# A change to a kernel

A Trainium2 kernel in raw Bass. Each change is traced through the code before it is run; then its result is given, and at the end why.

## The inputs

From the reference program:

~~~python
kernel_name = 'mk_seq_postln_d1_jaxref_r8_8e675a'
~~~

The reference program's inputs, by name, type and shape:

~~~text
L0_attn_x: float32 [4, 512, 256]
L0_attn_Wq: float32 [256, 256]
L0_attn_bq: float32 [256]
L0_attn_Wk: float32 [256, 256]
L0_attn_bk: float32 [256]
L0_attn_Wv: float32 [256, 256]
L0_attn_bv: float32 [256]
L0_attn_Wo: float32 [256, 256]
L0_attn_bo: float32 [256]
L0_ffn_w_gate: float32 [256, 8]
L0_ffn_w_gate_up: float32 [8, 256, 256]
L0_ffn_w_down: float32 [8, 128, 256]
L0_ffn_w_sh_gate_up: float32 [256, 1024]
L0_ffn_w_sh_down: float32 [512, 256]
~~~

## The kernel

This version passes the check below. Parts that the changes do not touch are left out, as marked.

~~~python
from contextlib import ExitStack
import numpy as np
import concourse.bass as bass
from concourse import mybir
F32 = mybir.dt.float32
F32R = mybir.dt.float32r
BF16 = mybir.dt.bfloat16
I32 = mybir.dt.int32
U32 = mybir.dt.uint32
ALU = mybir.AluOpType
ACT = mybir.ActivationFunctionType
AX = mybir.AxisListType
P = 128
NB, SEQ, D = 4, 512, 256
KD = D // P
NH, DH = 16, 16
HB = P // DH
NE, TOPK, IM, IS = 8, 2, 128, 512
CS = IS // P
TB = SEQ // P
T = NB * TB
TOK = NB * SEQ
NT = -(-((TOK * TOPK + NE * (P - 1)) // P) // 4) * 4
REG = TOK + P
SPARE = NE * REG
EPS_ATT, EPS_LN = 1e-6, 1e-5
AW = KD * 2 * D + KD * D + KD * D
WKV, WQ, WO = 0, KD * 2 * D, KD * 2 * D + KD * D
SH_GU = 0
SH_DN = SH_GU + KD * 2 * IS
EX = SH_DN + CS * D
EX_W = KD * 2 * IM + D
FW = EX + NE * EX_W
CHUNK = 512
NCH = FW // CHUNK
TAG = 2
HEAT = 12
DT = D + TAG
UNIT = 2
EARLY_B = 2
LAST_ACT = 1
RING = 4
WORDS = NT // RING + 1
WORD_TILES = RING + 2
NTW = (WORDS + 1) * RING
E_BITS = (NE - 1).bit_length()
C_ID, C_BLK = 0, P
C_HEAD = C_BLK + P
C_DEC = C_HEAD + HB
C_EPS = C_DEC + TB
C_IOTA = C_EPS + TB
C_TRI = C_IOTA + NE
C_TILE = C_TRI + P
C_TOK = C_TILE + NTW
C_FILL = C_TOK + T
NC_ = C_FILL + TAG
RSQRT_MAGIC = 0x5F3759DF
def build(nc, xT, x, watt, batt, bq, wffn, wgate, consts, out):
    x_scat = nc.dram_tensor("x_slots", [SPARE + P, DT], F32).ap()
    y_scat = nc.dram_tensor("y_pairs", [2 * TOK, D], F32).ap()
    ctx = ExitStack()
    with ctx:
        def sb(name, shape, dt=F32):
            return ctx.enter_context(nc.sbuf_tensor(name, shape, dt))
        def sem(name):
            return ctx.enter_context(nc.semaphore(name))
# ... lines 67 to 69 left out
        heat = sb("heat", [P, 512], BF16)
        one_f = sb("one_f", [P, P], F32R)
        b_row = sb("b_row", [P, 3 * D], F32R)
        bq_sb = sb("bq_sb", [P, KD])
        wg_sb = sb("wg_sb", [P, KD, NE])
# ... lines 75 to 78 left out
        stage = sb("stage", [P, 2, CHUNK])
        xt_raw = sb("xt_raw", [P, 2, KD, SEQ])
        xt_hi = sb("xt_hi", [P, 2, KD, SEQ], F32R)
        xt_lo = sb("xt_lo", [P, 2, KD, SEQ], F32R)
        x1 = sb("x1", [P, T, DT])
        wa_raw = x1[:, T // 2:, :].rearrange("p t d -> p (t d)")[:, 0:AW]
        k_sb = sb("k_sb", [P, TB, D])
        v_sb = sb("v_sb", [P, TB, KD, P + 1])
# ... lines 87 to 123 left out
        fill = sb("fill", [P, DT])
        sg, hf = xt_raw[:, 0], xt_raw[:, 1]
        hh_hi = xt_hi[:, :, :, :].rearrange("p a k n -> p (a k) n")
        hh_lo = xt_lo[:, :, :, :].rearrange("p a k n -> p (a k) n")
        xg = o_sb
        ey = x1_t[:, :, :].rearrange("p k (a n) -> p (k a) n", a=2)
        xe_hi, xe_lo = (o[:, 0, :].rearrange("p (a k n) -> p a k n", a=2, k=KD) for o in (ot_hi, ot_lo))
        he_hi, he_lo = (o[:, 1, 0:2 * IM].rearrange("p (a n) -> p a n", a=2) for o in (ot_hi, ot_lo))
        eg = q_t[:, 0, 0:2 * IM].rearrange("p (a n) -> p a n", a=2)
        eh = q_t[:, 1, 0:2 * IM].rearrange("p (a n) -> p a n", a=2)
        def homes(o):
            return o.rearrange("p (n i j d) -> p n i j d", n=1, i=UNIT, j=TOPK, d=D)
        free = [homes(k_sb[:, :, :].rearrange("p t d -> p (t d)")),
                homes(v_sb[:, :, :, :].rearrange("p t k n -> p (t k n)")[:, 0:TB * D]),
                homes(stage[:, :, :].rearrange("p a n -> p (a n)")),
                homes(x1_t[:, :, :].rearrange("p k n -> p (k n)")),
                homes(q_t[:, :, :].rearrange("p k n -> p (k n)")),
                homes(o_sb[:, :, :].rearrange("p t d -> p (t d)")[:, 0:TB * D])]
        n_pair = len(free)
        pair = [free[n % n_pair][:, 0] for n in range(T // UNIT)]
        ident = cst[:, C_ID:C_ID + P]
        blk = cst[:, C_BLK:C_BLK + P]
        headm = cst[:, C_HEAD:C_HEAD + HB]
        bank = [ctx.enter_context(nc.psum_tensor(f"bank{i}", [P, 512], F32)) for i in range(8)]
        lg_bank = bank[7][:, 0:TB * NE]
        def shared_sum(t):
            return bank[5 + t // 2][:, (t % 2) * D:(t % 2 + 1) * D]
        def x1t_bank(b, m):
            return bank[(4, 6)[m]] if b == NB - 1 else bank[2 + m]
        names = """
            heat_ready b_cleared ones_ready bf_ready bias_in bias_ready cst_in small_in
            watt_in0 watt_in0b watt_in1 watt_in2 kvw_split qw_split ow_split
            xt_half_in xt_in0 xt_in1 xhi_half_out xlo_half_out xhi_ready xlo_ready
            res_in0 res_in1 res_in2 res_in3 stage_in0 stage_in1 wf_split fill_made spare_in
            kv_mm kv_out q_mm q_out kvp_mm kvm_out num_mm o_out ot_mm ot_hi_out ot_lo_out
            y_mm r_out st_out mom_out nw_out nw_last_out x1_out
            x1t_mm x1f_out x1hi_out x1lo_out lg_mm lg_out
            hot_out gap_out exp_out wtop_out tags_out rank_mm base_out slots_out te_out rows_out pads_out pads_in
            scattered0 scattered1 scattered2 scattered3
            sgu_mm sg_out sh_out shh_out shl_out sdn_mm sres_out
            dst_out xt_e_mm xe_hi_out xe_lo_out egu_mm eg_out eh_out
            eht_mm he_hi_out he_lo_out ey_mm ey_out
            wy_out add_out acc_out bn_out ln_out ln_last_out fin_out fin_last_out stored
            dve_chain pool_chain""".split()
        S = {n: sem(n) for n in names}
        xg_in = [sem(f"xg_in{u}") for u in range(RING)]
        ey_st = [sem(f"ey_st{u}") for u in range(RING)]
        pair_in = [sem(f"pair_in{n}") for n in range(T // UNIT)]
        xt_in = [S["xt_in0"], S["xt_in1"]]
        stage_in = [S["stage_in0"], S["stage_in1"]]
        def rstd(v, link, h, fused):
            va, y, t, m = (nw[:, h, n, :] for n in range(4))
            link(v.tensor_scalar(va, mv[:, h, :, 1], EPS_LN, None, ALU.add))
            link(v.tensor_scalar(y.bitcast(I32), va.bitcast(I32), -0.5, float(RSQRT_MAGIC), ALU.mult, ALU.add))
            for _ in range(3):
                if fused:
                    link(v.scalar_tensor_tensor(t, y, -0.5, y, ALU.mult, ALU.mult))
                    link(v.tensor_tensor(t, t, va, ALU.mult))
                    link(v.scalar_tensor_tensor(y, t, 1.5, y, ALU.add, ALU.mult))
                else:
                    link(v.tensor_tensor(t, y, y, ALU.mult))
                    link(v.tensor_tensor(t, t, va, ALU.mult))
# ... lines 186 to 193 left out
        def _(sp):
            def load_xt(b):
                sp.dma_start(xt_raw[:, b % 2], xT[b].rearrange("p (k n) -> p k n", k=KD)).then_inc(xt_in[b % 2], 16)
            def load_res(b):
                sp.dma_start(x1[:, b * TB:(b + 1) * TB, 0:D], x[b].rearrange("(t p) d -> p t d", p=P)
                             ).then_inc(S[f"res_in{b}"], 16)
            for k in range(KD):
                w = slice(WKV + k * 2 * D, WKV + (k + 1) * 2 * D)
                sp.dma_start(wa_raw[:, w], watt[:, w]).then_inc(S["watt_in0" if k == 0 else "watt_in0b"], 16)
            sp.dma_start(cst[:, :], consts).then_inc(S["cst_in"], 16)
            sp.dma_start(wa_raw[:, WQ:WO], watt[:, WQ:WO]).then_inc(S["watt_in1"], 16)
            sp.dma_start(bq_sb[:, :], bq).then_inc(S["small_in"], 16)
            sp.dma_start(wg_sb[:, :, :], wgate).then_inc(S["small_in"], 16)
            load_xt(1)
            sp.dma_start(wa_raw[:, WO:AW], watt[:, WO:AW]).then_inc(S["watt_in2"], 16)
            load_res(0)
            load_res(1)
            def load_chunk(i):
                if i >= 2:
                    sp.wait_ge(S["wf_split"], 2 * (i - 1))
                sp.dma_start(stage[:, i % 2, :], wffn[:, i * CHUNK:(i + 1) * CHUNK]).then_inc(stage_in[i % 2], 16)
            for i in range(NCH):
                if i == 3:
                    sp.wait_ge(S["fill_made"], 1)
                    sp.dma_start(x_scat[SPARE:SPARE + P, :], fill[:, :]).then_inc(S["spare_in"], 16)
                if i == 6:
                    sp.wait_ge(S["ow_split"], 2)
                    sp.wait_ge(S["kv_mm"], TB // 2)
                    load_res(2)
                    load_res(3)
                if i in (2, 6):
                    b = 2 if i == 2 else 3
                    sp.wait_ge(S["xhi_ready"], b - 1)
                    sp.wait_ge(S["xlo_ready"], b - 1)
                    sp.wait_ge(S["kv_mm"], TB // 2)
                    load_xt(b)
                load_chunk(i)
            sp.wait_ge(S["pads_out"], 1)
            for e in range(NE):
                pad = sp.value_load(pad_row[0:1, e:e + 1], min_val=0, max_val=SPARE - P)
                sp.dma_start(x_scat[bass.ds(pad, P), :], fill[:, :]).then_inc(S["pads_in"], 16)
            for b in range(NB):
                sp.wait_ge(S[f"scattered{b}"], 16 * TOPK * TB)
            sp.wait_ge(S["pads_in"], 16 * NE)
            sp.wait_ge(S["spare_in"], 16)
            sp.wait_ge(S["rows_out"], 1)
            def load_tile(j, u):
                if j >= RING:
                    sp.wait_ge(S["xe_lo_out"], j - RING + 1)
                row = sp.value_load(row_i[0:1, RING - 1 + j:RING + j], min_val=0, max_val=SPARE)
                sp.dma_start(xg[:, u, :], x_scat[bass.ds(row, P), :]).then_inc(xg_in[u], 16)
            for j in range(NT):
                load_tile(j, j % RING)
            for u in range(RING):
                sp.wait_ge(ey_st[u], 16 * (NT // RING))
            for n in range(T // UNIT):
                if n >= n_pair:
                    sp.wait_ge(S["acc_out"], UNIT * (n - n_pair + 1))
                rows = slice(2 * n * UNIT * P, 2 * (n + 1) * UNIT * P)
                sp.dma_start(pair[n].rearrange("p i j d -> p i (j d)"),
                             y_scat[rows, :].rearrange("(i p j) d -> p i (j d)", p=P, j=TOPK)).then_inc(pair_in[n], 16)
            for n in range(T // UNIT):
                done = (n + 1) * UNIT - (T - TB)
                if done <= 0:
                    sp.wait_ge(S["fin_out"], (n + 1) * UNIT)
                else:
                    sp.wait_ge(S["fin_last_out"], min(done, TB - LAST_ACT))
                    if done > TB - LAST_ACT:
                        sp.wait_ge(S["fin_out"], T - TB + done - (TB - LAST_ACT))
                b, t = divmod(n * UNIT, TB)
                sp.dma_start(out[b].rearrange("(t p) d -> p t d", p=P)[:, t:t + UNIT, :],
                             x1[:, n * UNIT:(n + 1) * UNIT, 0:D]).then_inc(S["stored"], 16)
            sp.wait_ge(S["stored"], 16 * (T // UNIT))
        @block.tensor
        def _(pe):
            mm = nc.tensor.matmul
            def split3(o, w_hi, w_lo, m_hi, m_lo, start, stop, **more):
                mm(o, w_hi, m_hi, start=start, stop=False, **more)
                mm(o, w_hi, m_lo, start=False, stop=False, **more)
                return mm(o, w_lo, m_hi, start=False, stop=stop, **more)
            def proj_kv(b, t):
                i = b * TB + t
                if t == 0 and b >= 1:
                    pe.wait_ge(S["xhi_ready"], b + 1)
                    pe.wait_ge(S["xlo_ready"], b + 1)
                if i >= 2:
                    pe.wait_ge(S["kv_out"], i - 1)
                o = bank[t % 2][:, :]
                for k in range(KD):
                    c = slice(t * P, (t + 1) * P)
                    w = slice(WKV + k * 2 * D, WKV + (k + 1) * 2 * D)
                    split3(o, xt_hi[:, b % 2, k, c], xt_lo[:, b % 2, k, c], wa_hi[:, w], wa_lo[:, w], k == 0, False)
                mm(o, one_f[:, :], b_row[:, 0:2 * D], start=False, stop=True).then_inc(S["kv_mm"], 1)
            def proj_q(b, ms=range(KD)):
                if b == 0:
                    pe.wait_ge(S["qw_split"], 2)
                for m in ms:
                    if b >= 1:
                        pe.wait_ge(S["q_out"], KD * (b - 1) + m + 1)
                    if b >= 3:
                        pe.wait_ge(S["x1f_out"], KD * (b - 3) + m + 1)
                    o = bank[2 + m][:, :]
                    for k in range(KD):
                        w = slice(WQ + k * D + m * P, WQ + k * D + (m + 1) * P)
                        last = split3(o, wa_hi[:, w], wa_lo[:, w], xt_hi[:, b % 2, k, :], xt_lo[:, b % 2, k, :],
                                      k == 0, k == KD - 1)
                    last.then_inc(S["q_mm"], 1)
            def k_t_v(b):
                pe.wait_ge(S["kv_out"], TB * (b + 1))
                if b >= 1:
                    pe.wait_ge(S["ot_hi_out"], KD * (b - 1) + 1)
                    pe.wait_ge(S["ot_lo_out"], KD * (b - 1) + 1)
                for m in range(KD):
                    o = bank[4][:, m * (P + 1):(m + 1) * (P + 1)]
                    for t in range(TB):
                        last = mm(o, k_sb[:, t, m * P:(m + 1) * P], v_sb[:, t, m, :],
                                  start=(t == 0), stop=(t == TB - 1))
                last.then_inc(S["kvp_mm"], 1)
            def attend(b, ts):
                pe.wait_ge(S["kvm_out"], b + 1)
                pe.wait_ge(S["q_out"], KD * (b + 1))
                for t in ts:
# ... lines 316 to 320 left out
                    for m in range(KD):
                        last = mm(o[:, m * (P + HB):(m + 1) * (P + HB)], q_t[:, m, t * P:(t + 1) * P], kvm[:, m, :],
                                  start=True, stop=True)
                    last.then_inc(S["num_mm"], 1)
            def o_transposed(b):
# ... lines 326 to 336 left out
            def proj_o(b):
# ... lines 338 to 341 left out
                for t in range(TB):
                    if t >= 2:
                        pe.wait_ge(S["r_out"], TB * b + t - 1)
                    o = bank[5 + t % 2][:, 0:D]
                    mm(o, one_f[:, :], b_row[:, 2 * D:3 * D], start=True, stop=False)
                    for k in range(KD):
                        c = slice(t * P, (t + 1) * P)
                        w = slice(WO + k * D, WO + (k + 1) * D)
                        last = split3(o, ot_hi[:, k, c], ot_lo[:, k, c], wa_hi[:, w], wa_lo[:, w], False, k == KD - 1)
                    last.then_inc(S["y_mm"], 1)
            def x1_transposed(b):
                pe.wait_ge(S["x1_out"], TB * (b + 1))
                if b < NB - 2:
                    pe.wait_ge(S["q_out"], KD * (b + 3))
                for t in range(TB):
                    for m in range(KD):
                        last = nc.tensor.transpose(x1t_bank(b, m)[:, t * P:(t + 1) * P],
                                                   x1[:, b * TB + t, m * P:(m + 1) * P], ident)
                last.then_inc(S["x1t_mm"], 1)
            def router(b):
                pe.wait_ge(S["x1f_out"], KD * (b + 1))
                pe.wait_ge(S["ot_lo_out"], KD * min(b + 2, NB))
                if b >= 1:
                    pe.wait_ge(S["lg_out"], b)
                for t in range(TB):
                    for k in range(KD):
                        last = mm(lg_bank[:, t * NE:(t + 1) * NE], x1_t[:, k, t * P:(t + 1) * P], wg_sb[:, k, :],
                                  start=(k == 0), stop=(k == KD - 1))
                last.then_inc(S["lg_mm"], 1)
            def ranks(b):
                pe.wait_ge(S["hot_out"], b + 1)
                if b >= 2:
                    pe.wait_ge(S["r_out"], T)
                    pe.wait_ge(S["base_out"], b)
                o = bank[4 if b < 2 else 5][:, 0:(TB + 1) * NE]
                h = hot_m[:, b * TB * NE:(b + 1) * TB * NE]
                mm(o[:, 0:TB * NE], tri[:, :], h, start=True, stop=False, skip_group_check=True)
                for s in range(1, TB + 1):
                    last = mm(o[:, s * NE:], ones[:, :], h[:, 0:(TB + 1 - s) * NE], start=False, stop=(s == TB),
                              skip_group_check=True)
                last.then_inc(S["rank_mm"], 1)
            def shared_gu(b, c, part=None):
# ... lines 384 to 387 left out
                if i >= 2:
                    pe.wait_ge(S["sh_out"], i - 1)
                for g in range(2) if part is None else (part,):
                    o = bank[2 * (i % 2) + g][:, :]
                    for k in range(KD):
                        w = slice(SH_GU + k * 2 * IS + g * IS + c * P, SH_GU + k * 2 * IS + g * IS + (c + 1) * P)
                        last = split3(o, wf_hi[:, w], wf_lo[:, w], x1t_hi[:, b, k, :], x1t_lo[:, b, k, :],
                                      k == 0, k == KD - 1)
                if part != 0:
                    last.then_inc(S["sgu_mm"], 1)
            def shared_dn(b):
                pe.wait_ge(S["shh_out"], CS * (b + 1))
                pe.wait_ge(S["shl_out"], CS * (b + 1))
                for t in range(TB):
                    if b >= 1:
                        pe.wait_ge(S["sres_out"], TB * (b - 1) + 2 * (t // 2) + 2)
                    o = shared_sum(t)
                    for c in range(CS):
                        w = slice(SH_DN + c * D, SH_DN + (c + 1) * D)
                        n = slice(t * P, (t + 1) * P)
                        last = split3(o, hh_hi[:, c, n], hh_lo[:, c, n], wf_hi[:, w], wf_lo[:, w],
                                      c == 0, c == CS - 1)
                    if t % 2:
                        last.then_inc(S["sdn_mm"], 1)
            def first_kv():
                pe.wait_ge(S["xt_half_in"], 16)
                for k in range(KD):
                    pe.wait_ge(S["watt_in0" if k == 0 else "watt_in0b"], 16)
                    for t in range(TB // 2):
                        mm(bank[t][:, :], xt_raw[:, 0, k, t * P:(t + 1) * P],
                           wa_raw[:, WKV + k * 2 * D:WKV + (k + 1) * 2 * D], start=(k == 0), stop=False)
                pe.wait_ge(S["ones_ready"], 2)
                pe.wait_ge(S["bias_ready"], 1)
                for t in range(TB // 2):
                    mm(bank[t][:, :], one_f[:, :], b_row[:, 0:2 * D], start=False, stop=True).then_inc(S["kv_mm"], 1)
            pe.wait_ge(S["heat_ready"], 1)
            for _ in range(HEAT):
                mm(bank[7][:, :], heat[:, 0:P], heat[:, :], start=True, stop=True)
            first_kv()
            pe.wait_ge(S["xhi_ready"], 1)
            pe.wait_ge(S["xlo_ready"], 1)
            pe.wait_ge(S["kvw_split"], KD)
            proj_kv(0, 2)
            proj_kv(0, 3)
            proj_q(0)
            pe.wait_ge(S["bf_ready"], 1)
            pe.wait_ge(S["cst_in"], 16)
            pe.wait_ge(S["small_in"], 32)
            for b in range(NB):
                more = b + 1 < NB
                k_t_v(b)
                if more:
                    proj_kv(b + 1, 0)
                    proj_kv(b + 1, 1)
                    attend(b, range(0, 2))
                    if b >= 2:
                        ranks(b - 2)
                    proj_kv(b + 1, 2)
                    proj_kv(b + 1, 3)
                    attend(b, range(2, TB))
                    proj_q(b + 1, [0])
                    if b == 0:
                        o_transposed(b)
                        proj_q(b + 1, [1])
                    else:
                        proj_q(b + 1, [1])
                        o_transposed(b)
                        x1_transposed(b - 1)
                    proj_o(b)
                else:
                    pe.wait_ge(S["kv_out"], T)
                    pe.wait_ge(S["wf_split"], 2 * (EX // CHUNK))
                    shared_gu(0, 0, part=0)
# ... lines 461 to 491 left out
            def e_transposed(j, u, rounds):
                pe.wait_ge(xg_in[u], 16 * rounds)
                o = bank[(4, 7)[u % 2]]
                for k in range(KD):
                    last = nc.tensor.transpose(o[:, k * P:(k + 1) * P], xg[:, u, k * P:(k + 1) * P], ident)
                last.then_inc(S["xt_e_mm"], 1)
            def experts_of(q):
                word = pe.value_load(te_i[0:1, bass.ds(q, 1)], min_val=0, max_val=(1 << (E_BITS * WORD_TILES)) - 1)
                return [(word >> (E_BITS * n)) & (NE - 1) for n in range(WORD_TILES)]
            ex_hi, ex_lo = (o[:, EX:].rearrange("p (e n) -> p e n", e=NE) for o in (wf_hi, wf_lo))
            def e_gate_up(j, u, e):
                pe.wait_ge(S["xe_lo_out"], j + 1)
                o = bank[u % 2][:, 0:2 * IM]
                for k in range(KD):
                    n = slice(k * 2 * IM, (k + 1) * 2 * IM)
                    last = split3(o, xe_hi[:, u % 2, k, :], xe_lo[:, u % 2, k, :], ex_hi[:, bass.ds(e, 1), n],
                                  ex_lo[:, bass.ds(e, 1), n], k == 0, k == KD - 1)
                last.then_inc(S["egu_mm"], 1)
            def e_h_transposed(j, u):
                pe.wait_ge(S["eh_out"], j + 1)
                nc.tensor.transpose(bank[2 + u % 2][:, 0:P], eh[:, u % 2, :], ident).then_inc(S["eht_mm"], 1)
            def e_down(j, u, e):
                pe.wait_ge(S["he_lo_out"], j + 1)
                split3(bank[5 + u % 2][:, 0:D], he_hi[:, u % 2, :], he_lo[:, u % 2, :],
                       ex_hi[:, bass.ds(e, 1), KD * 2 * IM:], ex_lo[:, bass.ds(e, 1), KD * 2 * IM:],
                       True, True).then_inc(S["ey_mm"], 1)
            pe.wait_ge(S["te_out"], 1)
            pe.wait_ge(S["wf_split"], 2 * NCH)
# ... lines 520 to 557 left out
                shared_dn(b)
        @block.scalar
        def _(act):
            copy, activation = nc.scalar.copy, nc.scalar.activation
            HS = SEQ // 2
            def load_half(h, into):
                act.dma_start(xt_raw[:, 0, :, h * HS:(h + 1) * HS],
                              xT[0].rearrange("p (k n) -> p k n", k=KD)[:, :, h * HS:(h + 1) * HS]).then_inc(into, 16)
            load_half(0, S["xt_half_in"])
            act.wait_ge(S["b_cleared"], 2)
            act.dma_start(b_raw[0:1, :], batt).then_inc(S["bias_in"], 16)
            act.dma_start(b_raw[32:33, :], batt).then_inc(S["bias_in"], 16)
            load_half(1, xt_in[0])
            copy(warm[:, 1:2], warm[:, 0:1])
            def split_x_hi(b):
                act.wait_ge(xt_in[b % 2], 16 * (b // 2 + 1))
                if b >= 2:
                    act.wait_ge(S["q_mm"], KD * (b - 1))
                for k in range(KD):
                    last = copy(xt_hi[:, b % 2, k, :], xt_raw[:, b % 2, k, :])
                last.then_inc(S["xhi_ready"], 1)
            def kv_out(b, t):
                act.wait_ge(S["kv_mm"], b * TB + t + 1)
                if b >= 1 and t == 0:
                    act.wait_ge(S["kvp_mm"], b)
                o = bank[t % 2]
                activation(k_sb[:, t, :], o[:, 0:D], ACT.Relu, scale=cst[:, C_DEC + t:C_DEC + t + 1])
                copy(v_sb[:, t, :, 0:P], o[:, D:2 * D].rearrange("p (k n) -> p k n", k=KD)).then_inc(S["kv_out"], 1)
            def q_out(b, ms=range(KD)):
                for m in ms:
                    act.wait_ge(S["q_mm"], KD * b + m + 1)
                    if b >= 1:
                        act.wait_ge(S["num_mm"], TB * b)
                    activation(q_t[:, m, :], bank[2 + m][:, :], ACT.Relu, bias=bq_sb[:, m:m + 1]).then_inc(S["q_out"], 1)
            def ot_hi_out(b):
                act.wait_ge(S["ot_mm"], b + 1)
                if b >= 1:
                    act.wait_ge(S["y_mm"], TB * b)
                for m in range(KD):
                    copy(ot_hi[:, m, :], bank[(4, 7)[m]][:, :]).then_inc(S["ot_hi_out"], 1)
            def x1_apply(b):
                if b == NB - 1:
                    act.wait_ge(S["nw_last_out"], 1)
                else:
                    act.wait_ge(S["nw_out"], b + 1)
                for t in range(TB):
                    r = x1[:, b * TB + t, 0:D]
                    activation(r, r, ACT.Identity, scale=nw[:, b, 1, t:t + 1], bias=nw[:, b, 3, t:t + 1]
                               ).then_inc(S["x1_out"], 1)
            def x1f_out(b):
                act.wait_ge(S["x1t_mm"], b + 1)
                if b >= 1:
                    act.wait_ge(S["lg_mm"], b)
                    act.wait_ge(S["x1lo_out"], KD * b)
                for m in range(KD):
                    copy(x1_t[:, m, :], x1t_bank(b, m)[:, :]).then_inc(S["x1f_out"], 1)
                act.wait_ge(S["x1f_out"], KD * (b + 1))
                for m in range(KD):
                    copy(x1t_hi[:, b, m, :], x1_t[:, m, :]).then_inc(S["x1hi_out"], 1)
            def shared_sg(b, c):
                i = b * CS + c
                act.wait_ge(S["sgu_mm"], i + 1)
                if i >= 2:
                    act.wait_ge(S["sh_out"], i - 1)
                activation(sg[:, i % 2, :], bank[2 * (i % 2)][:, :], ACT.Silu).then_inc(S["sg_out"], 1)
            def shared_hh(b, c):
                i = b * CS + c
                act.wait_ge(S["sh_out"], i + 1)
                if c == 0 and b >= 1:
                    act.wait_ge(S["sdn_mm"], 2 * b)
                copy(hh_hi[:, c, :], hf[:, i % 2, :]).then_inc(S["shh_out"], 1)
            for h, (loaded, done) in enumerate(((S["xt_half_in"], S["xhi_half_out"]), (xt_in[0], S["xhi_ready"]))):
                n = slice(h * SEQ // 2, (h + 1) * SEQ // 2)
                act.wait_ge(loaded, 16)
                copy(xt_hi[:, 0, :, n], xt_raw[:, 0, :, n]).then_inc(done, 1)
            act.wait_ge(S["cst_in"], 16)
            for t in range(TB):
                kv_out(0, t)
            split_x_hi(1)
            act.wait_ge(S["small_in"], 32)
            q_out(0)
            for b in range(NB - 1):
                for t in range(TB):
                    kv_out(b + 1, t)
                if b >= 1:
                    x1_apply(b - 1)
                if b + 2 < NB:
                    split_x_hi(b + 2)
                if b == 0:
                    q_out(b + 1, [0])
                    ot_hi_out(b)
                    q_out(b + 1, [1])
                else:
                    q_out(b + 1)
                    ot_hi_out(b)
                if b >= 1:
                    x1f_out(b - 1)
            x1_apply(NB - 2)
            act.wait_ge(S["q_mm"], KD * NB)
            act.wait_ge(S["xlo_ready"], NB)
            shared_sg(0, 0)
            x1f_out(NB - 2)
            ot_hi_out(NB - 1)
            shared_sg(0, 1)
            shared_hh(0, 0)
            shared_hh(0, 1)
            shared_sg(0, 2)
            x1_apply(NB - 1)
            x1f_out(NB - 1)
            shared_hh(0, 2)
            shared_sg(0, 3)
            shared_hh(0, 3)
            shared_sg(1, 0)
            shared_sg(1, 1)
            for b in range(1, EARLY_B):
                if b >= 2:
                    shared_sg(b, 0)
                    shared_sg(b, 1)
                shared_hh(b, 0)
                shared_hh(b, 1)
                for c in (2, 3):
                    shared_sg(b, c)
                    shared_hh(b, c)
            act.wait_ge(S["gap_out"], 1)
            activation(wtmp[:, 1, :], wtmp[:, 0, :], ACT.Exp).then_inc(S["exp_out"], 1)
            def e_x_hi(j, u):
                act.wait_ge(S["xt_e_mm"], j + 1)
                copy(xe_hi[:, u % 2, :, :], bank[(4, 7)[u % 2]][:, 0:KD * P].rearrange("p (k n) -> p k n", k=KD)
                     ).then_inc(S["xe_hi_out"], 1)
            def e_silu(j, u):
                act.wait_ge(S["egu_mm"], j + 1)
                activation(eg[:, u % 2, :], bank[u % 2][:, 0:IM], ACT.Silu).then_inc(S["eg_out"], 1)
            def e_h_hi(j, u):
                act.wait_ge(S["eht_mm"], j + 1)
                copy(he_hi[:, u % 2, :], bank[2 + u % 2][:, 0:P]).then_inc(S["he_hi_out"], 1)
            def e_y(j, u, rounds):
                act.wait_ge(S["ey_mm"], j + 1)
                if rounds is not None:
                    act.wait_ge(ey_st[u], 16 * rounds)
                copy(ey[:, u, :], bank[5 + u % 2][:, 0:D]).then_inc(S["ey_out"], 1)
# ... lines 698 to 731 left out
            def apply_norm(b, t):
                if b == NB - 1:
                    act.wait_ge(S["ln_last_out"], 1)
                else:
                    act.wait_ge(S["ln_out"], b // 2 + 1)
                r = x1[:, b * TB + t, 0:D]
                activation(r, r, ACT.Identity, scale=nw[:, b, 1, t:t + 1], bias=nw[:, b, 3, t:t + 1]
                           ).then_inc(S["fin_out"], 1)
            def weigh_second(n):
                act.wait_ge(pair_in[n], 16)
                act.wait_ge(S["wtop_out"], 1)
                for i in range(n * UNIT, (n + 1) * UNIT):
                    y = pair[n][:, i % UNIT, 1, :]
                    activation(y, y, ACT.Identity, scale=w_top[:, 1, i:i + 1]).then_inc(S["wy_out"], 1)
# ... lines 746 to 773 left out
        def _(dve):
            v = nc.vector
            chain = [0]
            def link(*instructions):
                for ins in instructions:
                    chain[0] += 1
                    ins.then_inc(S["dve_chain"], 1)
                dve.wait_ge(S["dve_chain"], chain[0])
            def split_w(at, n):
                raw = wa_raw[:, at:at + n]
                link(v.tensor_copy(wa_hi[:, at:at + n], raw))
                return v.tensor_tensor(wa_lo[:, at:at + n], raw, wa_hi[:, at:at + n].bitcast(F32), ALU.subtract)
            v.memset(heat[:, :], 0.0).then_inc(S["heat_ready"], 1)
            v.memset(warm[:, :], 0.0).then_inc(S["b_cleared"], 1)
            v.memset(b_raw[:, :], 0.0).then_inc(S["b_cleared"], 1)
            v.memset(v_sb[:, :, :, P:P + 1], 1.0)
            link(v.memset(one_f[:, :].bitcast(F32), 0.0))
            link(v.memset(one_f[0:1, :].bitcast(F32), 1.0))
            v.memset(one_f[32:33, :].bitcast(F32), 1.0).then_inc(S["ones_ready"], 1)
            v.memset(ones[:, :], 1.0).then_inc(S["ones_ready"], 1)
            def split_first_x_lo(h, made, done):
                dve.wait_ge(made, 1)
                n = slice(h * SEQ // 2, (h + 1) * SEQ // 2)
                v.tensor_tensor(xt_lo[:, 0, :, n], xt_raw[:, 0, :, n], xt_hi[:, 0, :, n].bitcast(F32), ALU.subtract
                                ).then_inc(done, 1)
            dve.wait_ge(S["bias_in"], 32)
            link(v.tensor_copy(b_row[:, :], b_raw[:, :]))
            v.tensor_tensor(b_row[32:33, :], b_raw[32:33, :], b_row[32:33, :].bitcast(F32), ALU.subtract
                            ).then_inc(S["bias_ready"], 1)
            dve.wait_ge(S["watt_in0"], 16)
            split_w(WKV, 2 * D).then_inc(S["kvw_split"], 1)
            split_first_x_lo(0, S["xhi_half_out"], S["xlo_half_out"])
            dve.wait_ge(S["watt_in0b"], 16)
            split_w(WKV + 2 * D, 2 * D).then_inc(S["kvw_split"], 1)
            split_first_x_lo(1, S["xhi_ready"], S["xlo_ready"])
            dve.wait_ge(S["watt_in1"], 16)
            for k in range(KD):
                split_w(WQ + k * D, D).then_inc(S["qw_split"], 1)
            dve.wait_ge(S["watt_in2"], 16)
            for k in range(KD):
                split_w(WO + k * D, D).then_inc(S["ow_split"], 1)
            dve.wait_ge(S["cst_in"], 16)
            v.tensor_copy(tri[:, :], cst[:, C_TRI:C_TRI + P]).then_inc(S["bf_ready"], 1)
            v.memset(cnt[:, 1, :], 1.0)
            link(v.tensor_scalar(base[:, 0, :], cst[:, C_IOTA:C_IOTA + NE], float(REG), None, ALU.mult))
            def kvm_out(b):
                dve.wait_ge(S["kvp_mm"], b + 1)
                if b >= 1:
                    dve.wait_ge(S["num_mm"], TB * b)
                for m in range(KD):
                    o = bank[4][:, m * (P + 1):(m + 1) * (P + 1)]
                    v.tensor_tensor(kvm[:, m, 0:P], o[:, 0:P], blk, ALU.mult)
                    last = v.tensor_scalar(kvm[:, m, P:P + HB], headm, o[:, P:P + 1], None, ALU.mult)
                last.then_inc(S["kvm_out"], 1)
            def o_out(b, t):
                dve.wait_ge(S["num_mm"], TB * b + t + 1)
                o = bank[5 + t % 2][:, 0:KD * (P + HB)].rearrange("p (k n) -> p k n", k=KD)
                zt = z[:, t % 2]
                link(v.tensor_scalar(zt, o[:, :, P:P + HB], cst[:, C_EPS + t:C_EPS + t + 1], None, ALU.add))
                link(v.reciprocal(zt, zt))
                if t == 0 and b >= 1:
                    dve.wait_ge(S["ot_mm"], b)
                for m in range(KD):
                    last = v.tensor_tensor(
# ... lines 838 to 841 left out
            def ot_lo_out(b):
                if b >= 1:
                    dve.wait_ge(S["y_mm"], TB * b)
                for m in range(KD):
                    dve.wait_ge(S["ot_hi_out"], KD * b + m + 1)
                    v.tensor_tensor(ot_lo[:, m, :], bank[(4, 7)[m]][:, :], ot_hi[:, m, :].bitcast(F32),
                                    ALU.subtract).then_inc(S["ot_lo_out"], 1)
            def moments(b):
                dve.wait_ge(S[f"res_in{b}"], 16)
                def stats(t):
                    dve.wait_ge(S["r_out"], TB * b + t + 1)
                    v.bn_stats(stat[:, t, :], x1[:, b * TB + t, 0:D]).then_inc(S["st_out"], 1)
                for t in range(TB):
                    dve.wait_ge(S["y_mm"], TB * b + t + 1)
                    r = x1[:, b * TB + t, 0:D]
                    v.tensor_tensor(r, bank[5 + t % 2][:, 0:D], r, ALU.add).then_inc(S["r_out"], 1)
                    if t >= 1:
                        stats(t - 1)
                stats(TB - 1)
                dve.wait_ge(S["st_out"], TB * (b + 1))
                for t in range(TB):
                    v.bn_aggr(mv[:, b, t, :], stat[:, t, :]).then_inc(S["mom_out"], 1)
            def x1_norm(b):
                dve.wait_ge(S["mom_out"], TB * (b + 1))
                rstd(v, link, slice(b, b + 1), fused=True).then_inc(S["nw_last_out" if b == NB - 1 else "nw_out"], 1)
            def top_two(b):
                dve.wait_ge(S["lg_mm"], b + 1)
# ... lines 869 to 886 left out
            def shared_h(b, c):
                i = b * CS + c
                dve.wait_ge(S["sg_out"], i + 1)
                if i >= 2:
                    dve.wait_ge(S["shh_out"], i - 1)
                    dve.wait_ge(S["shl_out"], i - 1)
                v.tensor_tensor(hf[:, i % 2, :], bank[2 * (i % 2) + 1][:, :], sg[:, i % 2, :], ALU.mult
                                ).then_inc(S["sh_out"], 1)
            def shared_lo(b, c):
                i = b * CS + c
                dve.wait_ge(S["shh_out"], i + 1)
                v.tensor_tensor(hh_lo[:, c, :], hf[:, i % 2, :], hh_hi[:, c, :].bitcast(F32), ALU.subtract
                                ).then_inc(S["shl_out"], 1)
# ... lines 900 to 910 left out
            def gap():
                v.tensor_tensor(wtmp[:, 0, :], top_v[:, :, 1], top_v[:, :, 0], ALU.subtract).then_inc(S["gap_out"], 1)
            def slots(b):
                dve.wait_ge(S["rank_mm"], b + 1)
                o = bank[4 if b < 2 else 5]
                ts, es = slice(b * TB, (b + 1) * TB), slice(b * TB * NE, (b + 1) * TB * NE)
                v.tensor_tensor(base[:, b + 1, :], o[:, TB * NE:(TB + 1) * NE], base[:, b, :], ALU.add)
                ins = v.tensor_tensor(pos[:, es].rearrange("p (t e) -> p t e", t=TB),
                                      o[:, 0:TB * NE].rearrange("p (t e) -> p t e", t=TB),
                                      base[:, b, :].unsqueeze(1).broadcast_to([P, TB, NE]), ALU.add)
                ins.then_inc(S["base_out"], 1)
                dve.wait_ge(S["base_out"], b + 1)
                link(v.tensor_tensor(hot[:, :, es], hot[:, :, es], pos[:, es].unsqueeze(1).broadcast_to([P, TOPK, TB * NE]),
                                     ALU.mult))
                link(v.tensor_reduce(slot_f[:, :, ts], hot[:, :, es].rearrange("p j (t e) -> p j t e", e=NE), AX.X, ALU.add))
                v.tensor_copy(slot[:, :, ts], slot_f[:, :, ts]).then_inc(S["slots_out"], 1)
            def tile_experts():
# ... lines 928 to 946 left out
                def column(n):
                    return te_f[0:1, :].rearrange("p (q w) -> p q w", w=RING)[:, n // RING:n // RING + WORDS, n % RING]
                link(v.tensor_copy(te_w[:, :], column(WORD_TILES - 1)))
                for n in reversed(range(WORD_TILES - 1)):
                    word = te_w if n else te_i
                    ins = v.scalar_tensor_tensor(word[:, :], te_w[:, :], float(1 << E_BITS), column(n), ALU.mult, ALU.add)
                    if n:
                        link(ins)
                ins.then_inc(S["te_out"], 1)
            def weights():
                dve.wait_ge(S["exp_out"], 1)
                link(v.tensor_scalar(wtmp[:, 2, :], wtmp[:, 1, :], 1.0, None, ALU.add))
                link(v.reciprocal(w_top[:, 0, :], wtmp[:, 2, :]))
                v.tensor_tensor(w_top[:, 1, :], wtmp[:, 1, :], w_top[:, 0, :], ALU.mult).then_inc(S["wtop_out"], 1)
                dve.wait_ge(S["wtop_out"], 1)
            for b in range(NB - 1):
                kvm_out(b)
                if b >= 2:
                    top_two(b - 2)
                for t in range(TB):
                    o_out(b, t)
                    if b >= 1 and t == 1:
                        x1_norm(b - 1)
                    if b >= 2 and t == 2:
                        slots(b - 2)
                ot_lo_out(b)
                moments(b)
            b = NB - 1
            x1_norm(b - 1)
            kvm_out(b)
            top_two(b - 2)
            for t in range(TB):
                o_out(b, t)
                if t == 1:
                    slots(b - 2)
            dve.wait_ge(S["xhi_ready"], NB)
            dve.wait_ge(S["q_mm"], KD * NB)
            dve.wait_ge(S["xlo_ready"], NB)
            shared_h(0, 0)
            ot_lo_out(b)
            moments(b)
            x1_norm(b)
            shared_h(0, 1)
            top_two(b - 1)
            shared_lo(0, 0)
            shared_lo(0, 1)
            slots(b - 1)
            shared_h(0, 2)
            top_two(b)
            shared_h(0, 3)
            slots(b)
            gap()
            shared_lo(0, 2)
            shared_lo(0, 3)
            shared_h(1, 0)
            tile_experts()
            shared_h(1, 1)
            for b in range(1, EARLY_B):
                if b >= 2:
                    shared_h(b, 0)
                    shared_h(b, 1)
                shared_lo(b, 0)
                shared_lo(b, 1)
# ... lines 1010 to 1015 left out
            def e_x_lo(j, u):
                dve.wait_ge(S["xe_hi_out"], j + 1)
                v.scalar_tensor_tensor(dst[:, bass.ds(j, 1)], xg[:, u, D + 1:DT], te_f[:, bass.ds(j + (RING - 1), 1)],
                                       xg[:, u, D:D + 1], ALU.not_equal, ALU.add).then_inc(S["dst_out"], 1)
                v.tensor_tensor(xe_lo[:, u % 2, :, :],
                                bank[(4, 7)[u % 2]][:, 0:KD * P].rearrange("p (k n) -> p k n", k=KD),
                                xe_hi[:, u % 2, :, :].bitcast(F32), ALU.subtract).then_inc(S["xe_lo_out"], 1)
            def e_h(j, u):
                dve.wait_ge(S["eg_out"], j + 1)
                v.tensor_tensor(eh[:, u % 2, :], bank[u % 2][:, IM:2 * IM], eg[:, u % 2, :], ALU.mult
                                ).then_inc(S["eh_out"], 1)
            def e_h_lo(j, u):
                dve.wait_ge(S["he_hi_out"], j + 1)
                v.tensor_tensor(he_lo[:, u % 2, :], bank[2 + u % 2][:, 0:P], he_hi[:, u % 2, :].bitcast(F32),
                                ALU.subtract).then_inc(S["he_lo_out"], 1)
# ... lines 1031 to 1048 left out
            def combine(i):
                b = i // TB
                dve.wait_ge(S["add_out"], i + 1)
                r = x1[:, i, 0:D]
                v.scalar_tensor_tensor(r, pair[i // UNIT][:, i % UNIT, 0, :], w_top[:, 0, i:i + 1], r, ALU.mult, ALU.add
                                       ).then_inc(S["acc_out"], 1)
            def last_moments(b):
                for t in range(TB):
                    dve.wait_ge(S["acc_out"], b * TB + t + 1)
                    dve.wait_ge(S["sres_out"], b * TB + t + 1)
                    last = v.bn_stats(stat[:, t, :], x1[:, b * TB + t, 0:D])
                link(last)
                for t in range(TB):
                    v.bn_aggr(mv[:, b, t, :], stat[:, t, :]).then_inc(S["bn_out"], 1)
            def apply_norm(b, t):
                r = x1[:, b * TB + t, 0:D]
                v.tensor_scalar(r, r, nw[:, b, 1, t:t + 1], nw[:, b, 3, t:t + 1], ALU.mult, ALU.add
                                ).then_inc(S["fin_last_out"], 1)
# ... lines 1067 to 1092 left out
            dve.wait_ge(S["bn_out"], T)
            rstd(v, link, slice(NB - 1, NB), fused=True).then_inc(S["ln_last_out"], 1)
            dve.wait_ge(S["ln_last_out"], 1)
            for t in range(TB - LAST_ACT):
                apply_norm(NB - 1, t)
        @block.gpsimd
        def _(pool):
# ... lines 1100 to 1106 left out
            def link(ins):
                chain[0] += 1
                ins.then_inc(S["pool_chain"], 1)
                pool.wait_ge(S["pool_chain"], chain[0])
            def split_x_lo(b):
                pool.wait_ge(S["xhi_ready"], b + 1)
                for k in range(KD):
                    last = g.tensor_tensor(xt_lo[:, b % 2, k, :], xt_raw[:, b % 2, k, :],
                                           xt_hi[:, b % 2, k, :].bitcast(F32), ALU.subtract)
                last.then_inc(S["xlo_ready"], 1)
            def split_chunk(i):
                pool.wait_ge(stage_in[i % 2], 16 * (i // 2 + 1))
                c = slice(i * CHUNK, (i + 1) * CHUNK)
                g.tensor_copy(wf_hi[:, c], stage[:, i % 2, :]).then_inc(S["wf_split"], 1)
                pool.wait_ge(S["wf_split"], 2 * i + 1)
                g.tensor_tensor(wf_lo[:, c], stage[:, i % 2, :], wf_hi[:, c].bitcast(F32), ALU.subtract
                                ).then_inc(S["wf_split"], 1)
            def x1_lo(b):
                pool.wait_ge(S["x1hi_out"], KD * (b + 1))
                for m in range(KD):
                    g.tensor_tensor(x1t_lo[:, b, m, :], x1_t[:, m, :], x1t_hi[:, b, m, :].bitcast(F32),
                                    ALU.subtract).then_inc(S["x1lo_out"], 1)
# ... lines 1129 to 1140 left out
            for b in range(NB - 1):
                for n in range(per):
                    if b == 2 and n == 4:
                        scatter(0)
                        x1_lo(b - 1)
                    split_chunk(done)
                    done += 1
                    if n == 1 and b + 2 < NB:
                        split_x_lo(b + 2)
                    if n == 3 and b == 1:
                        x1_lo(b - 1)
            x1_lo(NB - 2)
# ... lines 1153 to 1156 left out
            def send(j, u):
                pool.wait_ge(S["ey_out"], j + 1)
                pool.wait_ge(S["dst_out"], j + 1)
                pool.indirect_dma_start(out=y_scat, out_offset=bass.IndirectOffsetOnAxis(ap=dst[:, j:j + 1], axis=0),
                                        in_=ey[:, u, :], in_offset=None,
                                        bounds_check=2 * TOK - 1, oob_is_err=False).then_inc(ey_st[u], 16)
            for j in range(NT):
                send(j, j % RING)
            def add_second(i):
                pool.wait_ge(S["wy_out"], i + 1)
                b = i // TB
                if b < EARLY_B:
                    pool.wait_ge(S["sres_out"], i + 1)
                g.tensor_tensor(x1[:, i, 0:D], pair[i // UNIT][:, i % UNIT, 1, :], x1[:, i, 0:D], ALU.add
                                ).then_inc(S["add_out"], 1)
            for i in range(T):
                add_second(i)
            pool.wait_ge(S["bn_out"], 2 * TB)
            rstd(g, link, slice(0, 2), fused=False).then_inc(S["ln_out"], 1)
            pool.wait_ge(S["bn_out"], 3 * TB)
            rstd(g, link, slice(2, 3), fused=False).then_inc(S["ln_out"], 1)
def constants():
    p = np.arange(P)
# ... lines 1180 to 1192 left out
def rows(w):
    return w.reshape(-1, P, w.shape[-1]).transpose(1, 0, 2).reshape(P, -1)
def kernel(**inputs):
# ... lines 1196 to 1212 left out
    arrays = {n: np.ascontiguousarray(v) for n, v in arrays.items()}
    nc = bacc.Bacc("TRN2", target_bir_lowering=False, num_devices=1)
    aps = [nc.dram_tensor(f"in_{n}", v.shape, mybir.dt.from_np(v.dtype), kind="ExternalInput").ap()
           for n, v in arrays.items()]
    out = nc.dram_tensor("out_0", [NB, SEQ, D], F32, kind="ExternalOutput").ap()
# ... lines 1218 to 1221 left out
~~~

## The check

Each version is built for the chip and then run in the instruction-level simulator with its race detector on. The run must end, and the outputs must be finite and agree with the reference within bounds. A version can fail by a data race, a semaphore race, a deadlock, NaN or inf, wrong values, a read of memory that it has not written, or a refusal by the build. The simulator fills memory that was never written with NaN and refuses most reads of bytes that still belong to an earlier tile.

## Change 1, to the kernel above

~~~diff
--- before.py
+++ after.py
@@ -148,12 +148,13 @@
         lg_bank = bank[7][:, 0:TB * NE]
         def shared_sum(t):
             return bank[5 + t // 2][:, (t % 2) * D:(t % 2 + 1) * D]
+        first_bank = [bank[n] for n in (0, 1, 4, 5)]
         def x1t_bank(b, m):
             return bank[(4, 6)[m]] if b == NB - 1 else bank[2 + m]
         names = """
             heat_ready b_cleared ones_ready bf_ready bias_in bias_ready cst_in small_in
             watt_in0 watt_in0b watt_in1 watt_in2 kvw_split qw_split ow_split
-            xt_half_in xt_in0 xt_in1 xhi_half_out xlo_half_out xhi_ready xlo_ready
+            xt_half_in xt_in0 xt_in1 xhi_half_out xlo_half_out xhi_ready xlo_first xlo_ready
             res_in0 res_in1 res_in2 res_in3 stage_in0 stage_in1 wf_split fill_made spare_in
             kv_mm kv_out q_mm q_out kvp_mm kvm_out num_mm o_out ot_mm ot_hi_out ot_lo_out
             y_mm r_out st_out mom_out nw_out nw_last_out x1_out
@@ -218,14 +219,17 @@
                     sp.dma_start(x_scat[SPARE:SPARE + P, :], fill[:, :]).then_inc(S["spare_in"], 16)
                 if i == 6:
                     sp.wait_ge(S["ow_split"], 2)
-                    sp.wait_ge(S["kv_mm"], TB // 2)
+                    sp.wait_ge(S["kv_mm"], TB)
                     load_res(2)
                     load_res(3)
                 if i in (2, 6):
                     b = 2 if i == 2 else 3
                     sp.wait_ge(S["xhi_ready"], b - 1)
-                    sp.wait_ge(S["xlo_ready"], b - 1)
-                    sp.wait_ge(S["kv_mm"], TB // 2)
+                    if b == 2:
+                        sp.wait_ge(S["xlo_first"], 1)
+                    else:
+                        sp.wait_ge(S["xlo_ready"], 1)
+                    sp.wait_ge(S["kv_mm"], TB)
                     load_xt(b)
                 load_chunk(i)
             sp.wait_ge(S["pads_out"], 1)
@@ -273,11 +277,12 @@
                 return mm(o, w_lo, m_hi, start=False, stop=stop, **more)
             def proj_kv(b, t):
                 i = b * TB + t
-                if t == 0 and b >= 1:
+                if t == 0:
                     pe.wait_ge(S["xhi_ready"], b + 1)
-                    pe.wait_ge(S["xlo_ready"], b + 1)
-                if i >= 2:
-                    pe.wait_ge(S["kv_out"], i - 1)
+                    pe.wait_ge(S["xlo_ready"], b)
+                    if b == 1:
+                        pe.wait_ge(S["kvw_split"], KD)
+                pe.wait_ge(S["kv_out"], i - 1)
                 o = bank[t % 2][:, :]
                 for k in range(KD):
                     c = slice(t * P, (t + 1) * P)
@@ -410,25 +415,34 @@
                     if t % 2:
                         last.then_inc(S["sdn_mm"], 1)
             def first_kv():
+                def product(t, k):
+                    mm(first_bank[t][:, :], xt_raw[:, 0, k, t * P:(t + 1) * P],
+                       wa_raw[:, WKV + k * 2 * D:WKV + (k + 1) * 2 * D], start=(k == 0), stop=False)
+                def bias(t):
+                    mm(first_bank[t][:, :], one_f[:, :], b_row[:, 0:2 * D], start=False, stop=True
+                       ).then_inc(S["kv_mm"], 1)
                 pe.wait_ge(S["xt_half_in"], 16)
                 for k in range(KD):
                     pe.wait_ge(S["watt_in0" if k == 0 else "watt_in0b"], 16)
                     for t in range(TB // 2):
-                        mm(bank[t][:, :], xt_raw[:, 0, k, t * P:(t + 1) * P],
-                           wa_raw[:, WKV + k * 2 * D:WKV + (k + 1) * 2 * D], start=(k == 0), stop=False)
+                        product(t, k)
+                pe.wait_ge(xt_in[0], 16)
+                for k in range(KD):
+                    product(TB // 2, k)
                 pe.wait_ge(S["ones_ready"], 2)
                 pe.wait_ge(S["bias_ready"], 1)
-                for t in range(TB // 2):
-                    mm(bank[t][:, :], one_f[:, :], b_row[:, 0:2 * D], start=False, stop=True).then_inc(S["kv_mm"], 1)
+                for t in range(TB // 2 + 1):
+                    bias(t)
+                for k in range(KD):
+                    product(TB - 1, k)
+                bias(TB - 1)
             pe.wait_ge(S["heat_ready"], 1)
             for _ in range(HEAT):
                 mm(bank[7][:, :], heat[:, 0:P], heat[:, :], start=True, stop=True)
             first_kv()
             pe.wait_ge(S["xhi_ready"], 1)
-            pe.wait_ge(S["xlo_ready"], 1)
-            pe.wait_ge(S["kvw_split"], KD)
-            proj_kv(0, 2)
-            proj_kv(0, 3)
+            pe.wait_ge(S["xlo_half_out"], 1)
+            pe.wait_ge(S["xlo_first"], 1)
             proj_q(0)
             pe.wait_ge(S["bf_ready"], 1)
             pe.wait_ge(S["cst_in"], 16)
@@ -580,7 +594,7 @@
                 act.wait_ge(S["kv_mm"], b * TB + t + 1)
                 if b >= 1 and t == 0:
                     act.wait_ge(S["kvp_mm"], b)
-                o = bank[t % 2]
+                o = first_bank[t] if b == 0 else bank[t % 2]
                 activation(k_sb[:, t, :], o[:, 0:D], ACT.Relu, scale=cst[:, C_DEC + t:C_DEC + t + 1])
                 copy(v_sb[:, t, :, 0:P], o[:, D:2 * D].rearrange("p (k n) -> p k n", k=KD)).then_inc(S["kv_out"], 1)
             def q_out(b, ms=range(KD)):
@@ -631,9 +645,11 @@
                 act.wait_ge(loaded, 16)
                 copy(xt_hi[:, 0, :, n], xt_raw[:, 0, :, n]).then_inc(done, 1)
             act.wait_ge(S["cst_in"], 16)
-            for t in range(TB):
-                kv_out(0, t)
+            kv_out(0, 0)
+            kv_out(0, 1)
             split_x_hi(1)
+            kv_out(0, 2)
+            kv_out(0, 3)
             act.wait_ge(S["small_in"], 32)
             q_out(0)
             for b in range(NB - 1):
@@ -654,7 +670,7 @@
                     x1f_out(b - 1)
             x1_apply(NB - 2)
             act.wait_ge(S["q_mm"], KD * NB)
-            act.wait_ge(S["xlo_ready"], NB)
+            act.wait_ge(S["xlo_ready"], NB - 1)
             shared_sg(0, 0)
             x1f_out(NB - 2)
             ot_hi_out(NB - 1)
@@ -796,19 +812,19 @@
                 n = slice(h * SEQ // 2, (h + 1) * SEQ // 2)
                 v.tensor_tensor(xt_lo[:, 0, :, n], xt_raw[:, 0, :, n], xt_hi[:, 0, :, n].bitcast(F32), ALU.subtract
                                 ).then_inc(done, 1)
+            split_first_x_lo(0, S["xhi_half_out"], S["xlo_half_out"])
             dve.wait_ge(S["bias_in"], 32)
             link(v.tensor_copy(b_row[:, :], b_raw[:, :]))
             v.tensor_tensor(b_row[32:33, :], b_raw[32:33, :], b_row[32:33, :].bitcast(F32), ALU.subtract
                             ).then_inc(S["bias_ready"], 1)
-            dve.wait_ge(S["watt_in0"], 16)
-            split_w(WKV, 2 * D).then_inc(S["kvw_split"], 1)
-            split_first_x_lo(0, S["xhi_half_out"], S["xlo_half_out"])
-            dve.wait_ge(S["watt_in0b"], 16)
-            split_w(WKV + 2 * D, 2 * D).then_inc(S["kvw_split"], 1)
-            split_first_x_lo(1, S["xhi_ready"], S["xlo_ready"])
             dve.wait_ge(S["watt_in1"], 16)
             for k in range(KD):
                 split_w(WQ + k * D, D).then_inc(S["qw_split"], 1)
+            split_first_x_lo(1, S["xhi_ready"], S["xlo_first"])
+            dve.wait_ge(S["watt_in0"], 16)
+            split_w(WKV, 2 * D).then_inc(S["kvw_split"], 1)
+            dve.wait_ge(S["watt_in0b"], 16)
+            split_w(WKV + 2 * D, 2 * D).then_inc(S["kvw_split"], 1)
             dve.wait_ge(S["watt_in2"], 16)
             for k in range(KD):
                 split_w(WO + k * D, D).then_inc(S["ow_split"], 1)
@@ -981,7 +997,7 @@
                     slots(b - 2)
             dve.wait_ge(S["xhi_ready"], NB)
             dve.wait_ge(S["q_mm"], KD * NB)
-            dve.wait_ge(S["xlo_ready"], NB)
+            dve.wait_ge(S["xlo_ready"], NB - 1)
             shared_h(0, 0)
             ot_lo_out(b)
             moments(b)
~~~

### Trace

1. The diff, hunk by hunk.
 - `first_bank` names banks 0, 1, 4, 5; a new semaphore `xlo_first` is added.
 - SP: the waits before `load_res(2)`, `load_res(3)` and `load_xt(2)`, `load_xt(3)` become `kv_mm` 4 (from 2); `xlo_first` 1 for b=2; `xlo_ready` 1 for b=3.
 - PE `proj_kv`: now only for b>=1, with `xlo_ready` b and `kvw_split` 2 at b==1.
 - PE `first_kv`: all four tiles of batch 0 from `xt_raw` and `wa_raw`. Then waits on `xhi_ready`, `xlo_half_out`, `xlo_first` before `proj_q(0)`.
 - ACT: `kv_out(0, t)` reads `first_bank[t]`; `split_x_hi(1)` moves between tiles 1 and 2; one wait becomes `xlo_ready` 3.
 - DVE: the first low half moves ahead of the bias; WQ splits precede WKV splits; the second low half signals `xlo_first`; a late wait becomes `xlo_ready` 3.

2. Count of `xlo_ready`. Formerly DVE gave the first increment and Pool the rest. Now only `split_x_lo(b)` on Pool gives them: b=1 makes 1, b=2 makes 2, b=3 makes 3. The call for b=1 lies in left-out Pool lines; the printed calls are `split_x_lo(b + 2)` for b=0 and 1. Before the change, `proj_kv(1, 0)` waited for 2 with one increment from DVE, and `load_xt(3)` also needed 2 before batch 3 could exist, so the call is there. New waits: SP 1 before `load_xt(3)`, `proj_kv(1,0)` 1, `proj_kv(2,0)` 2, `proj_kv(3,0)` 3, ACT and DVE 3. The maximum is 3, so every printed wait is reachable. An unseen wait for 4 cannot be judged.

3. Does PE read the second half of `xt_raw[:, 0]` before it lands? Tile 2 is columns 256 to 383, tile 3 is 384 to 511. `pe.wait_ge(xt_in[0], 16)` stands before `product(TB // 2, k)`, and `load_half(1, xt_in[0])` is the first increment. Can another increment meet that wait? `load_xt(2)` also posts on `xt_in[0]`, but SP first waits `kv_mm` 4, reached only by `bias(TB - 1)`, after PE passed the wait. ACT's own wait of 16 is likewise ahead of `xhi_ready` 1, for which SP waits before `load_xt(2)`. The value 16 is thus unambiguous.

4. `load_xt(2)` overwriting `xt_raw[:, 0]`. Readers: the two ACT copies (the second posts `xhi_ready`), the two DVE subtractions (the second posts `xlo_first`), and eight fp32 products. The PSUM page of the Trainium skill calls ScalarE and VectorE queues strict FIFO, and the matmuls complete in program order, so the later signal covers the earlier reader on each engine. On DVE there are also several `link` waits between the two subtractions. `kv_mm` 4 covers tile 3, the last product. The old value of 2 would not have; the hunk raises it.

5. `load_res(2)` and `load_res(3)` overwrite `wa_raw`, which is `x1[:, 8:]`. Its readers are PE's products on WKV (`kv_mm` 4) and DVE's six splits. WKV is now split between WQ and WO, still ahead of the `ow_split` pair on DVE. `ow_split` 2 therefore follows every DVE reader.

6. `load_xt(3)` overwrites `xt_raw[:, 1]`. It waits `xhi_ready` 2, posted by `split_x_hi(1)`, and `xlo_ready` 1, posted by `split_x_lo(1)`. Those are exactly the two readers of batch 1. `split_x_hi(1)` waits `xt_in[1]` 16, and the second DMA on that semaphore is behind `xhi_ready` 2.

7. PSUM. Heat uses bank 7. `first_kv` opens groups in banks 0, 1, 4, 5, one group each, so no `start` clears another group's bits. ACT reads bank 4 after `kv_mm` 3 while PE fills bank 5, then banks 2 and 3 for `proj_q(0)`: no shared bank. Next writer of bank 4: `k_t_v(0)` behind `kv_out` 4, which ACT posts after reading banks 4 and 5. Bank 5 is next written by `attend` (body partly left out), later on PE than that wait. DVE touches bank 4 only after `kvp_mm` 1.

8. Banks 0 and 1 at b=1. `proj_kv(1,0)` has i=4 and waits `kv_out` 3: tile 0's reader of bank 0 is done. `proj_kv(1,1)` waits 4. `proj_kv(1,2)`, i=6, waits 5: `kv_out(1,0)` has read bank 0. At the end, i=15 waits 14, covering `kv_out(3,1)`. The omitted `if i >= 2` matters only for i<2, which no longer occurs. `kv_mm` reaches 4 in `first_kv`, then 5 to 16, in step with ACT's `b * TB + t + 1`.

9. Operands of `proj_q(0)`. Does `xhi_ready` 1 cover both halves of `xt_hi`? DVE waited `xhi_half_out` before posting `xlo_half_out`, which PE waits on, and `xhi_ready` covers the second. `xlo_half_out` and `xlo_first` cover both halves of `xt_lo`; `qw_split` 2 covers WQ. The removed `kvw_split` wait went with `proj_kv(0, 2)` and reappears at `proj_kv(1, 0)`, the first reader of `wa_hi` at WKV. Both its DVE splits are linked copies followed by the signalled subtraction.

10. Reuse of `xt_hi[:, 0]` and `xt_lo[:, 0]`. `split_x_hi(2)` waits `q_mm` 2, and `proj_q(0)` is now the only PE reader. It also waits `xt_in[0]` 32, whose DMA was behind `xlo_first`, so DVE's reads of `xt_hi` are done. Pool's `split_x_lo(2)` waits `xhi_ready` 3 and inherits both orders.

11. Could the reordering lock? SP issues WKV, constants, WQ, batch 1 and WO with no wait. ACT's loads need only `b_cleared` 2, posted by the opening DVE memsets. DVE's first moved subtraction waits `xhi_half_out`, which needs only the first half's load and ACT's copy. Then `bias_in`, `watt_in1`, `xhi_ready` 1, `watt_in0`, `watt_in0b`, `watt_in2`: none depends on PE. PE's `bias(0)` needs `ones_ready` and `bias_ready`, both therefore reachable. ACT's `split_x_hi(1)` before `kv_out(0, 2)` waits a DMA SP issued before its first wait. SP's stop at i=2 needs `kv_mm` 4, and nothing in `first_kv` needs chunks. No cycle arises.

12. Values. Tiles 2 and 3 change from three split products to one fp32 product, the form tiles 0 and 1 already had, with the same bias row pair (rows 0 and 32 of `b_row`). `k_sb` scaling still uses `C_DEC + t`. Nothing is dropped or doubled.

13. Weighing. No fault was met. The riskiest new access is PE's reading of `xt_raw[:, 0]` and `wa_raw` for tiles 2 and 3, closed by `sp.wait_ge(S["kv_mm"], TB)` ahead of both overwriting loads; next is bank 4 and 5 reuse, closed by `pe.wait_ge(S["kv_out"], TB * (b + 1))`. The remaining doubt lies in left-out lines that may mention `xlo_ready`. The forecast is that the version passes.

Verdict before the run: it passes the check (chance of passing: 92 in 100).

### Result

The version passed the check. It also gave the right result on a Trainium2 chip.

## Why change 1 passed

A near version failed with a data race:

~~~text
RaceCondition: Single-core race (core 0)
WRITE(xt_raw) without proper synchronization with prior op READ(xt_raw) which is PE instruction #22, but this WRITE is only synchronized with PE instructions through #20. The current op is SDMA packets on HWDGE queue of SP (qSPDynamicHW) engines 0,1,2,3,4,5,6,7,8,9,10,11,12,13,14,15 (#12 on engine 0).
Prior Instruction I-888 :  PE Matmult out=[dt.float32@bank5_set:[[512, 128], [1, 512]]] in=[dt.float32@x1_set+2064:[[4128, 128], [1, 512]], dt.float32@xt_raw_set+384:[[2048, 128], [1, 128]]] start_tensor_calc=True stop_tensor_calc=False tile_size=(128, 128) tile_position=(0, 0) 
[cut]
~~~

From that version to this one (the hunks that bear on the fault; 6 others are left out):

~~~diff
--- before.py
+++ after.py
@@ -220,5 +220,5 @@
                 if i == 6:
                     sp.wait_ge(S["ow_split"], 2)
-                    sp.wait_ge(S["kv_mm"], TB // 2)
+                    sp.wait_ge(S["kv_mm"], TB)
                     load_res(2)
                     load_res(3)
@@ -226,6 +226,9 @@
                     b = 2 if i == 2 else 3
                     sp.wait_ge(S["xhi_ready"], b - 1)
-                    sp.wait_ge(S["xlo_ready"], b - 1)
-                    sp.wait_ge(S["kv_mm"], TB // 2)
+                    if b == 2:
+                        sp.wait_ge(S["xlo_first"], 1)
+                    else:
+                        sp.wait_ge(S["xlo_ready"], 1)
+                    sp.wait_ge(S["kv_mm"], TB)
                     load_xt(b)
                 load_chunk(i)
~~~

The easiest place to break is `load_xt(2)`, the SP load that overwrites `xt_raw[:, 0]`. The change makes PE read that half for all four tiles, where `first_kv` formerly read it only for tiles 0 and 1. The line that keeps it right is `sp.wait_ge(S["kv_mm"], TB)`: the fourth increment comes from `bias(TB - 1)`, issued after the last raw product. The Trainium skill's PSUM page says matmuls start and complete in program order.

The near version waits for `TB // 2`, that is 2. Its message names a read of `xt_raw_set+384` into bank 5 with `start_tensor_calc=True`, which is `product(3, 0)`. Counted from one, PE has 12 heat matmuls, 6 products and 3 biases before it: the read is #22, and `bias(1)`, which brings `kv_mm` to 2, is #20, the message's two numbers. The message calls the write an SP DMA; `load_xt(2)` is the only printed SP load into that half.

In the earlier passing kernel 2 sufficed, because tiles 2 and 3 read `xt_hi` and `xt_lo`. The matching wait before `load_res(2)` protects `wa_raw` likewise; its lower value was not reported by this run. The deciding rule, that a DMA's overwrite must be synchronized with each compute engine's last read of the bytes, is the one the message applies, here to PE's read.

The trace in hindsight. The forecast was right. Step 4 decided it: it listed eight raw products, took `kv_mm` 4 as covering tile 3, and said "The old value of 2 would not have", which the near run confirms. Step 13 names the same line. Step 2 inferred the `split_x_lo(1)` call from left-out Pool lines, and step 7 rested on the partly printed `attend`; the simulator pass settles both for the checker, and the open doubt over unseen `xlo_ready` waits. On the chip only a right result is reported.

To carry over. When a change makes more tiles read a raw input buffer, recount the semaphore value that each later overwrite of that buffer waits for, so that it covers the last new reader and not only the old ones.
